# A change to a kernel

A Trainium2 kernel in raw Bass for eight cores. Each change is traced through the code before it is run; then its result is given, and at the end why.

## The inputs

From the reference program:

~~~python
kernel_name = 'mk_seq_postln_d1_jaxref_1024_49daa0'
def setup_inputs(seed: int = 0):
    np.random.seed(seed)
    _w = jnp.asarray
    def _L0_attn_setup():
        import jax, jax.numpy as jnp
        import numpy as np
        HEADS = 16
        EPS = 1e-06
        key = jax.random.key(seed)
        k0, k1, k2, k3, k4 = jax.random.split(key, 5)
        b, t, dim = (2, 2048, 1024)
        scale = 0.02
        return {'hidden_states': jax.random.normal(k0, (b, t, dim), dtype=jnp.float32), 'Wq': jax.random.normal(k1, (dim, dim), dtype=jnp.float32) * scale, 'Wk': jax.random.normal(k2, (dim, dim), dtype=jnp.float32) * scale, 'Wv': jax.random.normal(k3, (dim, dim), dtype=jnp.float32) * scale, 'Wo': jax.random.normal(k4, (dim, dim), dtype=jnp.float32) * scale}
    _L0_attn_in = _L0_attn_setup()
    def _L0_ffn_setup():
        import jax, jax.numpy as jnp
        import numpy as np
        B, S, IN, OUT = (4, 8192, 1024, 1024)
        EPS = 1e-06
        def _xla_quantized_matmul(x2d, weight_q, weight_scale):
            amax = jnp.max(jnp.abs(x2d), axis=-1, keepdims=True)
            x_scale = jnp.maximum(amax, EPS) / 127.0
            x_q = jnp.clip(jnp.round(x2d / x_scale), -128, 127).astype(jnp.int8)
            acc = jax.lax.dot_general(x_q, weight_q, (((1,), (1,)), ((), ())), preferred_element_type=jnp.int32)
            return acc.astype(jnp.float32) * x_scale * weight_scale[None, :]
        key = jax.random.key(seed)
        k1, k2, k3, k4 = jax.random.split(key, 4)
        x = jax.random.normal(k1, (B, S, IN), dtype=jnp.float32)
        weight_q = jax.random.randint(k2, (OUT, IN), -128, 128, dtype=jnp.int32).astype(jnp.int8)
        weight_scale = jax.random.uniform(k3, (OUT,), dtype=jnp.float32, minval=0.001, maxval=0.01)
        bias = jax.random.normal(k4, (OUT,), dtype=jnp.float32) * 0.01
        return {'x': x, 'weight_q': weight_q, 'weight_scale': weight_scale, 'bias': bias}
    _L0_ffn_in = _L0_ffn_setup()
    _d = {
        "L0_attn_hidden_states": _L0_attn_in["hidden_states"],
        "L0_attn_Wq": _L0_attn_in["Wq"],
        "L0_attn_Wk": _L0_attn_in["Wk"],
        "L0_attn_Wv": _L0_attn_in["Wv"],
        "L0_attn_Wo": _L0_attn_in["Wo"],
        "L0_ffn_weight_q": _L0_ffn_in["weight_q"],
        "L0_ffn_weight_scale": _L0_ffn_in["weight_scale"],
        "L0_ffn_bias": _L0_ffn_in["bias"],
    }
    _x0 = _d["L0_attn_hidden_states"]
    _d["L0_attn_hidden_states"] = jax.random.normal(jax.random.fold_in(jax.random.key(seed), 1), (8, 2048, 1024), dtype=_x0.dtype)
    del _x0
    return _d
~~~

## The kernel

This version passes the check below. Lines that stand in the diff are not repeated here, as marked.

~~~python
import contextlib
import numpy as np
import concourse.bass as bass
import concourse.mybir as mybir
from concourse.bass_utils import run_bass_kernel_spmd
F32 = mybir.dt.float32
F16 = mybir.dt.float16
I8 = mybir.dt.int8
AF = mybir.ActivationFunctionType
ALU = mybir.AluOpType
AX = mybir.AxisListType
NCORES = 8
T = 2048
D = 1024
H = 16
NT = T // 128
NCH = D // 128
NP = H // 2
QC = T // 512
RSQRT2 = 0.7071067811865476
QSCALE = 0.125
EPS_Z = 1e-6
EPS_LN = 1e-5
HMAGIC = 1536.0
# ... lines 25 to 31 stand in the diff
VB = 130
VROW = NP * VB
SUM_DOWN = 2.0 ** -11
class Sem:
    def __init__(self, handle, name):
        self.h = handle
        self.n = 0
        self.name = name
class Prog:
    ENGINES = ("sync", "gpsimd", "tensor", "scalar", "vector")
    def __init__(self, nc, stack):
        self.nc = nc
        self.stack = stack
        self.q = {e: [] for e in self.ENGINES}
        self.passed = {}
        self.done = {e: self.sem("done_" + e) for e in ("gpsimd", "tensor", "scalar", "vector")}
    def sem(self, name):
        return Sem(self.stack.enter_context(self.nc.semaphore(name)), name)
    def _queue(self, eng, fn, waits, sem, k):
        todo = []
        for tok in waits:
            if tok is None:
                continue
            s, v = tok
            key = (eng, s.name)
            if v <= 0 or self.passed.get(key, 0) >= v:
                continue
            self.passed[key] = v
            todo.append((s, v))
        self.q[eng].append((todo, fn, sem, k))
    def op(self, eng, fn, waits=(), inc=True):
        s = self.done[eng]
        self._queue(eng, fn, waits, s if inc else None, 1)
        if inc:
            s.n += 1
        return (s, s.n)
    def dma(self, eng, fn, sem, waits=()):
        self._queue(eng, fn, waits, sem, 16)
        sem.n += 16
        return (sem, sem.n)
    def emit(self):
        def play(eng, todo):
            for waits, fn, sem, k in todo:
                for s, v in waits:
                    eng.wait_ge(s.h, v)
                inst = fn(eng)
                if sem is not None:
                    inst.then_inc(sem.h, k)
        with self.nc.Block() as block:
            for name in self.ENGINES:
                todo = self.q[name]
                if not todo:
                    continue
                getattr(block, name)(lambda eng, todo=todo: play(eng, todo))
def build_nc():
    nc = bass.Bass("TRN2", target_bir_lowering=False,
                   dynamic_dma_scratch_size=4096)
    d_xtok = nc.dram_tensor("x_tok", [T, D], F32, kind="ExternalInput").ap()
    d_xT = nc.dram_tensor("xT", [QC, 128, NCH * 512], F32, kind="ExternalInput").ap()
    d_wq = nc.dram_tensor("wq", [NP, 128, D], F32, kind="ExternalInput").ap()
    d_wk = nc.dram_tensor("wk", [NP, 128, D], F32, kind="ExternalInput").ap()
    d_wv = nc.dram_tensor("wv", [2, 128, NCH * 512], F32, kind="ExternalInput").ap()
    d_wo = nc.dram_tensor("wo", [2, 128, NCH * 512], F32, kind="ExternalInput").ap()
    d_wf = nc.dram_tensor("wf", [2, 128, NCH * 512], I8, kind="ExternalInput").ap()
    d_wsb = nc.dram_tensor("wsb", [128, D], F32, kind="ExternalInput").ap()
# ... lines 97 to 103 stand in the diff
    def sb(name, cols, dt, at=None, parts=128):
        size = cols * {F32: 4, F16: 2, I8: 1}[dt]
        if at is None:
            at = place[0]
            place[0] += (size + 31) // 32 * 32
        return nc.alloc_sbuf_tensor_at(name, [parts, cols], dt, offset=at)
    kT = sb("kT", NP * T, F16)
    vx = sb("vx", NT * VROW, F16)
    qT = sb("qT", QRING * 512, F16)
    slot = [sb(f"slot{i}", NCH * 512, F16) for i in range(3)]
    wr = sb("wr", WRING * D, F16)
    wv = sb("wv_sb", 2 * NCH * 512, F16)
    wo = sb("wo_sb", 2 * NCH * 512, F16)
# ... lines 117 to 124 stand in the diff
    biasb = sb("biasb_sb", D, F32)
# ... lines 126 to 133 stand in the diff
    sel, fold, step = cst[:, 384:576], cst[:, 576:704], cst[:, 704:1216]
    x_slot = [1, 0, 2, 1]
    o_slot = [1, 0, 2, 0]
    assert place[0] <= nc.sbuf_usable_end, place[0]
    c_rs = consts[:, 0:1]
    c_eps = consts[:, 1:2]
    def st(i):
        return lambda a, b: stat[:, i * NT + a: i * NT + b]
    (S1a, S1b, SQ, MX, MN, M1, V1, MSQ, XS, RQ, S2, MM2, D1, S2a, S2b, SQ2) = [
        st(i) for i in range(16)]
    ps = [ctx.enter_context(nc.psum_tensor(f"ps{i}", [128, 1024], F32)) for i in range(2)]
    oab = ctx.enter_context(nc.psum_tensor("oab", [128, 1024], F32))
    fb = [ctx.enter_context(nc.psum_tensor(f"fb{i}", [128, 512], F32)) for i in range(2)]
    sem_c = {}
    tok_c = {}
    def load_c(name, dst, src):
        sem_c[name] = P.sem("c_" + name)
        tok_c[name] = P.dma("sync", lambda e: e.dma_start(dst[:, :], src), sem_c[name])
    load_c("cst", cst, d_cst)
    P.op("vector", lambda e: e.memset(consts[:, 0:1], RSQRT2), inc=False)
    P.op("vector", lambda e: e.memset(consts[:, 1:2], EPS_LN), inc=False)
    vx_ones = vx[:, :].rearrange("p (b g) -> p b g", g=VB)[:, :, 64:66]
    t_const = P.op("vector", lambda e: e.memset(vx_ones, 1.0))
    tok_x = {}
    def xs(c, fi, a=0, b=512):
        return slot[x_slot[c]][:, fi * 512 + a: fi * 512 + b]
    def load_x(c, pieces, waits=()):
        w = NCH // pieces
        for i in range(pieces):
            s = P.sem(f"x{c}_{i}")
            a, b = i * w * 512, (i + 1) * w * 512
            t = P.dma("gpsimd", lambda e, c=c, a=a, b=b: e.dma_start(
                slot[x_slot[c]][:, a:b], d_xT[c, :, a:b]), s, waits)
            for fi in range(i * w, (i + 1) * w):
                tok_x[(c, fi)] = t
    tok_w = {}
    ring_order = [(c, w, j) for c in range(QC) for w in ("wk", "wq") for j in range(NP)]
    ring_place = {key: i % WRING for i, key in enumerate(ring_order)}
    ring_used = {}
    ring_next = [0]
    sem_ring = [P.sem(f"ring{i}") for i in range(WRING)]
    def load_ring():
        i = ring_next[0]
        if i >= len(ring_order):
            return
        before = None
        if i >= WRING:
            before = ring_used.get(ring_order[i - WRING])
            if before is None:
                return
        ring_next[0] += 1
        c, w, j = ring_order[i]
        src = (d_wk if w == "wk" else d_wq)[j]
        k = i % WRING
        tok_w[ring_order[i]] = P.dma("gpsimd", lambda e: e.dma_start(
            wr[:, k * D:(k + 1) * D], src), sem_ring[k], [before])
    def load_w2(name, dst, src, half, pieces, waits=()):
        w = NCH // pieces
        for i in range(pieces):
            s = P.sem(f"{name}{half}_{i}")
            a, b = i * w * 512, (i + 1) * w * 512
            t = P.dma("gpsimd", lambda e, a=a, b=b: e.dma_start(
                dst[:, half * NCH * 512 + a: half * NCH * 512 + b], src[half, :, a:b]), s, waits)
            for fi in range(i * w, (i + 1) * w):
                tok_w[(name, half, fi)] = t
    load_ring()
    load_x(0, 4)
    for j in range(WRING - 1):
        load_ring()
    bank = {"n": 0, "free": [None, None]}
# ... lines 204 to 209 stand in the diff
        for i, (lhs, rhs, w) in enumerate(pairs):
            tok = P.op("tensor", lambda e, lhs=lhs, rhs=rhs, i=i: e.matmul(
                out, lhs, rhs, start=(i == 0), stop=(i == n - 1)),
                list(w) + (list(waits) if i == 0 else []), inc=(i == n - 1))
            if i == n - 1:
                box.append(tok)
            if i % per == per - 1:
                yield per
    evac_q = {}
    evac_k = {}
    evac_v = {}
    t_slast = {}
    t_xdone = {}
    def proj_qk(c, p, which):
        if which == "wq" and c * NP + p >= QRING:
            while t_slast.get(c * NP + p - QRING) is None:
                yield 0
        bk, bi, free = take()
        r = ring_place[(c, which, p)]
        pairs = []
        for fi in range(NCH):
            pairs.append((wr[:, r * D + fi * 128: r * D + (fi + 1) * 128], xs(c, fi),
                          [tok_x[(c, fi)], tok_w[(c, which, p)]]))
        box = []
        yield from mm8(bk[:, :], pairs, [free], box)
        ring_used[(c, which, p)] = box[0]
        t_xdone[c] = box[0]
        load_ring()
        if which == "wk":
            dst = kT[:, p * T + c * 512: p * T + (c + 1) * 512]
            tok = P.op("vector", lambda e: e.tensor_copy(dst, bk[:, :]), [box[0]])
            evac_k[(c, p)] = tok
        else:
            s = (c * NP + p) % QRING
            dst = qT[:, s * 512:(s + 1) * 512]
            tok = P.op("vector", lambda e: e.tensor_scalar(dst, bk[:, :], QSCALE, None, ALU.mult),
                       [box[0], t_slast.get(c * NP + p - QRING)])
            evac_q[(c, p)] = tok
        bank["free"][bi] = tok
    def proj_v(c, tt, half):
        kt = c * 4 + tt
        bk, bi, free = take()
        pairs = []
        for fi in range(NCH):
            pairs.append((xs(c, fi, tt * 128, (tt + 1) * 128),
                          wv[:, (half * NCH + fi) * 512:(half * NCH + fi + 1) * 512],
                          [tok_x[(c, fi)], tok_w[("wv", half, fi)]]))
        box = []
        yield from mm8(bk[:, :], pairs, [free], box)
        t_xdone[c] = box[0]
        base = kt * VROW + half * 4 * VB
        dst = vx[:, base: base + 4 * VB].rearrange("p (q g) -> p q g", g=VB)
        src = bk[:, :].rearrange("p (q a d) -> p q a d", a=2, d=64)
        P.op("vector", lambda e: e.tensor_copy(dst[:, :, 0:64], src[:, :, 0, :]), [box[0]], inc=False)
        tok = P.op("vector", lambda e: e.tensor_copy(dst[:, :, 66:130], src[:, :, 1, :]))
        evac_v[(c, tt, half)] = tok
        bank["free"][bi] = tok
    t_bs = {}
    def block_sums(c):
        for a, b in ((0, 3 * VB), (3 * VB, 6 * VB), (6 * VB, 8 * VB)):
            bk, bi, free = take()
            waits = [free, tok_c["cst"], t_const] + [evac_v[(c, tt, half)] for tt in range(4)
                                                     for half in range(2)]
            for j in range(4):
                kt = 4 * c + j
                tok = P.op("tensor", lambda e, j=j, kt=kt, bk=bk, a=a, b=b: e.matmul(
                    bk[:, 0:b - a], sel[:, 63 - j:191 - j], vx[:, kt * VROW + a: kt * VROW + b],
                    start=(j == 0), stop=(j == 3 and c == 0)), waits, inc=(j == 3 and c == 0))
                waits = []
                if j % 2:
                    yield 2
            if c:
                tok = P.op("tensor", lambda e, bk=bk, a=a, b=b: e.matmul(
                    bk[:, 0:b - a], fold, bs[(c - 1) % 2][:, a:b], start=False, stop=True),
                    [t_bs[c - 1]])
            dst = bs[c % 2]
            t = P.op("vector", lambda e, bk=bk, a=a, b=b: e.tensor_copy(dst[:, a:b], bk[:, 0:b - a]),
                     [tok, t_oconst.get(c - 2)])
            t = P.op("vector", lambda e, bk=bk, a=a, b=b: e.tensor_tensor(
                dst[64:128, a:b], bk[64:128, 0:b - a], dst[64:128, a:b], ALU.subtract), [t])
# ... lines 290 to 312 stand in the diff
        out.append(([(4 * c, 0, 512, 0)], 512, 128))
        out.append(([(4 * c + 2, 256, 256, 0)], 256, 128))
        out.append(([(4 * c + 3, 384, 128, 0), (4 * c + 1, 128, 384, 128)], 512, 256))
        return out
    gu = [0]
    def attention(c):
        seq = []
        for p in range(NP):
            tiles = u_tiles(c)
            for i, (subs, cols, diag) in enumerate(tiles):
                seq.append((p, i, len(tiles), subs, cols, diag, gu[0]))
                gu[0] += 1
        def scores(p, i, n, subs, cols, diag, g):
            pt = ps[g % 2]
            s = (c * NP + p) % QRING
            waits = [t_sq.get(g - 2), evac_q[(c, p)]]
            for k, (kt, qo, w, col) in enumerate(subs):
                waits.append(evac_k[(kt // 4, p)])
                for ab in range(2):
                    r = ab * 64
                    last = ab == 1 and k == len(subs) - 1
                    tok = P.op("tensor", lambda e, r=r, kt=kt, qo=qo, w=w, col=col, ab=ab: e.matmul(
                        pt[:, ab * 512 + col: ab * 512 + col + w],
                        kT[r:r + 64, p * T + kt * 128: p * T + (kt + 1) * 128],
                        qT[r:r + 64, s * 512 + qo: s * 512 + qo + w],
                        start=True, stop=True, tile_position=(r, 0)), waits, inc=last)
                    waits = []
            t_s[g] = tok
            if i == n - 1:
                t_slast[c * NP + p] = tok
            u = ub[g % NU]
            src = pt[:, :].rearrange("p (a w) -> p a w", a=2)[:, :, 0:cols]
            dst = u[:, :].rearrange("p (a w) -> p a w", a=2)[:, :, 0:cols]
            tok = P.op("scalar", lambda e: e.activation(dst, src, AF.Square, bias=c_rs, scale=RSQRT2),
                       [t_s[g], t_o.get(g - NU), t_const])
# ... lines 348 to 366 stand in the diff
                    last = ab == 1 and k == len(subs) - 1
                    tok = P.op("tensor", lambda e, base=base, qo=qo, w=w, col=col, ab=ab, k=k: e.matmul(
                        oab[:, ab * 512 + qo: ab * 512 + qo + w],
                        vx[:, base: base + 128],
                        u[:, ab * 512 + col: ab * 512 + col + w],
                        start=False, stop=(i == n - 1 and k == len(subs) - 1)),
                        waits + [evac_v[(kt // 4, kt % 4, p // 4)]], inc=last)
                    waits = []
            t_o[g] = tok
# ... lines 376 to 389 stand in the diff
                t = P.op("vector", lambda e: e.tensor_scalar(
# ... lines 391 to 397 stand in the diff
                    rzb[b][64:128, :], d_z[b, 512:1024][None, :].broadcast_to([64, 512])), sem_zb[b])
                def norm():
# ... lines 400 to 407 stand in the diff
            if j >= LOOK:
                outputs(*seq[j - LOOK])
            yield 1
    sem_xl = [P.sem(f"xl{i}") for i in range(NX1)]
    sem_ou = [P.sem(f"ou{i}") for i in range(NX1)]
    t_xl = {}
    t_out = {}
    t_x1 = {}
    t_sq1 = {}
    t_chain = {}
    t_xq = {}
    t_xqT = {}
    t_tr = {}
    t_r2 = {}
    t_ff = {}
    t_mm2 = {}
    t_odone = {}
    t_xb = {}
    t_junk = [None]
    quant = [0]
    def load_tile(t):
# ... lines 429 to 438 stand in the diff
            for p in range(NP):
                pairs.append((slot[o_slot[c]][:, p * 512 + tt * 128: p * 512 + (tt + 1) * 128],
                              wo[:, (half * NCH + p) * 512:(half * NCH + p + 1) * 512],
                              [t_norm[c * NP + p], tok_w[("wo", half, p)]]))
            box = []
            yield from mm8(bk[:, :], pairs, [free], box)
            t_odone[c] = box[0]
            acc = (S1a if half == 0 else S1b)(t, t + 1)
            xh = x1[b][:, half * 512:(half + 1) * 512]
# ... lines 448 to 461 stand in the diff
        t = V(lambda e: e.tensor_tensor(M1(a, b), S1a(a, b), S1b(a, b), ALU.add), [t_chain[t0 + 1]])
        t = V(lambda e: e.tensor_scalar(M1(a, b), M1(a, b), INV1024, None, ALU.mult), [t])
# ... lines 464 to 483 stand in the diff
            return
        quant[0] += 2
        for k in (t0, t0 + 1):
            bf = k % NX1
            t_xq[k] = P.op("vector", lambda e, k=k, bf=bf: e.tensor_scalar(
                xq[k % 2][:, :], x1[bf][:, :], S2(k, k + 1), MM2(k, k + 1), ALU.mult, ALU.add),
# ... lines 490 to 495 stand in the diff
        for j in range(NCH):
            tok = P.op("tensor", lambda e, j=j: e.transpose(
                pt[:, j * 128:(j + 1) * 128], xq[t % 2][:, j * 128:(j + 1) * 128], ident),
                waits, inc=(j == NCH - 1))
            waits = []
            if j % 4 == 3:
# ... lines 502 to 516 stand in the diff
            pairs = []
            for fi in range(NCH):
                pairs.append((xqT[t % 2][:, fi * 128:(fi + 1) * 128],
                              wf[:, (half * NCH + fi) * 512:(half * NCH + fi + 1) * 512],
                              [te, tok_w[("wf", half, fi)]]))
            box = []
            yield from mm8(bk[:, :], pairs, [free], box)
            t_ff[t] = box[0]
            xh = x1[b][:, half * 512:(half + 1) * 512]
            t1 = P.op("vector", lambda e, bk=bk, half=half: e.scalar_tensor_tensor(
                bk[:, :], bk[:, :], XS(t, t + 1), wsb[:, half * 512:(half + 1) * 512],
                ALU.mult, ALU.mult), [box[0], tok_c["wsb"]])
            acc = (S2a if half == 0 else S2b)(t, t + 1)
            tok = P.op("vector", lambda e, bk=bk, xh=xh, acc=acc: e.scalar_tensor_tensor(
# ... lines 531 to 540 stand in the diff
        t = V(lambda e: e.tensor_tensor(M1(a, b), S2a(a, b), S2b(a, b), ALU.add), [t_r2[t0 + 1]])
        t = V(lambda e: e.tensor_scalar(M1(a, b), M1(a, b), INV1024, None, ALU.mult), [t])
# ... lines 543 to 572 stand in the diff
            if kind == "K":
                yield from proj_qk(c, i, "wk")
            elif kind == "Q":
                yield from proj_qk(c, i, "wq")
            elif kind == "V":
                yield from proj_v(c, i % 4, i // 4)
            elif kind == "S":
                yield from block_sums(c)
# ... lines 581 to 587 stand in the diff
                yield from post(c - 1, [it])
    def drive(main, steps, fill, total):
# ... lines 590 to 596 stand in the diff
                if w is None:
                    live = False
                elif w == 0:
                    given += 0.01
# ... lines 601 to 649 stand in the diff
    return nc
_NC_CACHE = None
def kernel(L0_attn_hidden_states, L0_attn_Wq, L0_attn_Wk, L0_attn_Wv,
           L0_attn_Wo, L0_ffn_weight_q, L0_ffn_weight_scale, L0_ffn_bias):
    global _NC_CACHE
    hs = np.asarray(L0_attn_hidden_states, dtype=np.float32)
    assert hs.shape == (NCORES, T, D)
    def by_pairs(w):
        w = np.asarray(w, np.float32).T.reshape(NCH, 128, NP, 128)
        return np.ascontiguousarray(w.transpose(2, 1, 0, 3)).reshape(NP, 128, D)
    def by_halves(w, dt):
        w = np.asarray(w, dt).T.reshape(NCH, 128, 2, 512)
        return np.ascontiguousarray(w.transpose(2, 1, 0, 3)).reshape(2, 128, NCH * 512)
    wsb = np.ascontiguousarray(np.broadcast_to(
        np.asarray(L0_ffn_weight_scale, np.float32)[None, :], (128, D)))
    biasb = np.ascontiguousarray(np.broadcast_to(
        np.asarray(L0_ffn_bias, np.float32)[None, :], (128, D)))
    tri = np.triu(np.ones((128, 128), np.float16))
    tri2 = np.ascontiguousarray(np.concatenate([tri, tri], axis=1))
    identm = np.eye(128, dtype=np.float16)
    sel = np.zeros((128, 192), np.float16)
    sel[:, 64] = SUM_DOWN
    sel[:, 128] = SUM_DOWN
    fold = np.zeros((128, 128), np.float16)
    step = np.zeros((128, 512), np.float16)
    for r in (0, 64):
        fold[r:r + 5, 0] = 1.0
        fold[r:r + 5, 64] = 1.0
        step[r, :] = 0.5 / SUM_DOWN
        for i in range(1, 4):
            step[r + i, 128 * i:] = 0.5 / SUM_DOWN
    cst = np.ascontiguousarray(np.concatenate([tri2, identm, sel, fold, step], axis=1))
    if _NC_CACHE is None:
        _NC_CACHE = build_nc()
    nc = _NC_CACHE
    shared = {
        "wq": by_pairs(L0_attn_Wq), "wk": by_pairs(L0_attn_Wk),
        "wv": by_halves(L0_attn_Wv, np.float32), "wo": by_halves(L0_attn_Wo, np.float32),
        "wf": by_halves(L0_ffn_weight_q, np.int8), "wsb": wsb, "biasb": biasb,
        "cst": cst,
    }
    in_maps = []
    for i in range(NCORES):
        xt = hs[i].T.reshape(NCH, 128, QC, 512).transpose(2, 1, 0, 3)
        in_maps.append({
            "x_tok": np.ascontiguousarray(hs[i]),
            "xT": np.ascontiguousarray(xt).reshape(QC, 128, NCH * 512),
            **shared,
        })
    res = run_bass_kernel_spmd(nc, in_maps, core_ids=list(range(NCORES)))
    out = np.stack([res.results[i]["out"] for i in range(NCORES)], axis=0)
    return out.astype(np.float32)
~~~

## The check

Each version is built for the chip and then run in the instruction-level simulator with its race detector on. The run must end, and the outputs must be finite and agree with the reference within bounds. A version can fail by a data race, a semaphore race, a deadlock, NaN or inf, wrong values, a read of memory that it has not written, or a refusal by the build. The simulator fills memory that was never written with NaN and refuses most reads of bytes that still belong to an earlier tile.

## Change 1, to the kernel above

~~~diff
--- before.py
+++ after.py
@@ -25,7 +25,10 @@
 INV1024 = 1.0 / 1024.0
 INV127 = 1.0 / 127.0
 NU = 4
-LOOK = 2
+LOOK = 3
+NB = 6
+STEP_US = 0.86
+SLOT_US = 0.215
 QRING = 8
 NX1 = 4
 WRING = 7
@@ -97,7 +100,7 @@
     d_biasb = nc.dram_tensor("biasb", [128, D], F32, kind="ExternalInput").ap()
     d_cst = nc.dram_tensor("cst", [128, 1216], F16, kind="ExternalInput").ap()
     d_out = nc.dram_tensor("out", [T, D], F32, kind="ExternalOutput").ap()
-    d_z = nc.dram_tensor("zscr", [2, 1024], F32, kind="Internal").ap()
+    d_z = nc.dram_tensor("zscr", [NB, 1024], F32, kind="Internal").ap()
     ctx = contextlib.ExitStack()
     P = Prog(nc, ctx)
     place = [4224]
@@ -117,8 +120,9 @@
     wf = sb("wf_sb", 2 * NCH * 512, F16)
     x1 = [sb(f"x1{i}", D, F32) for i in range(NX1)]
     ub = [sb(f"u{i}", 1024, F16) for i in range(NU)]
-    osb = [sb(f"osb{i}", 1024, F32) for i in range(2)]
+    osb = [sb(f"osb{i}", 1024, F32) for i in range(2)] + x1
     rzb = [sb(f"rzb{i}", 512, F32) for i in range(2)]
+    rzb += [sb(f"rzb{i + 2}", 512, F32, at=place[0] + 2048 * i) for i in range(4)]
     xq = [sb(f"xq{i}", D, F16) for i in range(2)]
     xqT = [sb(f"xqT{i}", D, F16) for i in range(2)]
     wsb = sb("wsb_sb", D, F32)
@@ -126,8 +130,8 @@
     bs = [sb(f"bs{i}", VROW, F16) for i in range(2)]
     cst = sb("cst_sb", 1216, F16)
     consts = sb("consts", 8, F32)
-    zg = [sb(f"zg{i}", 16, F32, parts=64) for i in range(2)]
-    rz = [sb(f"rz{i}", 16, F32, parts=64) for i in range(2)]
+    zg = [sb(f"zg{i}", 16, F32, parts=64) for i in range(NB)]
+    rz = [sb(f"rz{i}", 16, F32, parts=64) for i in range(NB)]
     stat = sb("stat", 16 * NT, F32)
     junk = sb("junk", D, I8)
     tri2, ident = cst[:, 0:256], cst[:, 256:384]
@@ -204,6 +208,7 @@
     def take():
         i = bank["n"] % 2
         bank["n"] += 1
+        run_until(lambda: not callable(bank["free"][i]))
         return fb[i], i, bank["free"][i]
     def mm8(out, pairs, waits, box, per=2):
         n = len(pairs)
@@ -290,23 +295,30 @@
             bank["free"][bi] = t
         t_bs[c] = t
     t_oconst = {}
-    clock = {"step": 0}
+    clock = {"now": 0.0, "n": 0}
     later = []
-    def at_step(n, fn):
-        later.append((clock["step"] + n, fn))
-    def run_later(force=False):
-        while later and (force or later[0][0] <= clock["step"]):
-            later.pop(0)[1]()
+    def at(delay, fn):
+        later.append((clock["now"] + delay, clock["n"], fn))
+        clock["n"] += 1
+        later.sort(key=lambda x: x[:2])
+    def run_later():
+        while later and later[0][0] <= clock["now"]:
+            later.pop(0)[2]()
+    def run_until(there):
+        while not there():
+            clock["now"] = max(clock["now"], later[0][0])
+            later.pop(0)[2]()
     t_u = {}
     t_sq = {}
     t_o = {}
     t_s = {}
-    t_oev = [None]
+    t_oev = [None, None]
+    t_buf = {}
     t_norm = {}
-    sem_zg = [P.sem(f"zg{i}") for i in range(2)]
-    sem_zs = [P.sem(f"zs{i}") for i in range(2)]
-    sem_zb = [P.sem(f"zb{i}") for i in range(2)]
-    sem_mv = [P.sem(f"mv{i}") for i in range(2)]
+    sem_zg = [P.sem(f"zg{i}") for i in range(NB)]
+    sem_zs = [P.sem(f"zs{i}") for i in range(NB)]
+    sem_zb = [P.sem(f"zb{i}") for i in range(NB)]
+    sem_mv = [P.sem(f"mv{i}") for i in range(NB)]
     t_ofree = {}
     def u_tiles(c):
         out = [([(kt, 0, 512, 0)], 512, 0) for kt in range(4 * c)]
@@ -348,19 +360,23 @@
             t_sq[g] = tok
             if diag:
                 ud = u[:, :].rearrange("p (a w) -> p a w", a=2)[:, :, 0:diag]
-                tok = P.op("vector", lambda e: e.scalar_tensor_tensor(
-                    ud, ud, 0.5, tri2[:, None, 0:diag].broadcast_to([128, 2, diag]),
-                    ALU.add, ALU.mult), [t_sq[g], tok_c["cst"]])
-            t_u[g] = tok
+                def mask():
+                    t_u[g] = P.op("vector", lambda e: e.scalar_tensor_tensor(
+                        ud, ud, 0.5, tri2[:, None, 0:diag].broadcast_to([128, 2, diag]),
+                        ALU.add, ALU.mult), [t_sq[g], tok_c["cst"]])
+                at(1.0, mask)
+            else:
+                t_u[g] = tok
         def outputs(p, i, n, subs, cols, diag, g):
             u = ub[g % NU]
+            run_until(lambda: g in t_u)
             waits = [t_u[g]]
             if i == 0:
                 for ab in range(2):
                     base = p * VB + ab * 2
                     t_oconst[c] = P.op("tensor", lambda e, ab=ab, base=base: e.matmul(
                         oab[:, ab * 512: ab * 512 + 512], bs[c % 2][:, base: base + 128], step,
-                        start=True, stop=False), [t_oev[0], t_bs[c], t_const])
+                        start=True, stop=False), [t_oev[ab], t_bs[c], t_const])
             for k, (kt, qo, w, col) in enumerate(subs):
                 for ab in range(2):
                     base = kt * VROW + p * VB + ab * 2
@@ -376,14 +392,20 @@
             if i == n - 1:
                 finish(c * NP + p, p, tok)
         def finish(k, p, tok):
-            b = k % 2
-            tok = P.op("scalar", lambda e: e.copy(osb[b][:, :], oab[:, :]),
-                       [tok, t_norm.get(k - 2)])
-            t_oev[0] = tok
+            b = k % (NB if c == 0 else 2)
+            before = t_buf.get(b)
+            if before:
+                run_until(lambda: before[0] in t_norm)
+                before = t_norm[before[0]]
+            t_buf[b] = (k,)
+            t_oev[0] = P.op("scalar", lambda e: e.copy(osb[b][:, 0:512], oab[:, 0:512]),
+                            [tok, before])
+            t_oev[1] = P.op("vector", lambda e: e.tensor_copy(osb[b][:, 512:1024], oab[:, 512:1024]),
+                            [tok, before])
             P.dma("sync", lambda e: e.dma_start(zg[b][0:32, :], osb[b][64:65, 0:512]),
-                  sem_zg[b], [tok, t_norm.get(k - 2)])
+                  sem_zg[b], [t_oev[0], before])
             tz = P.dma("sync", lambda e: e.dma_start(zg[b][32:64, :], osb[b][62:63, 512:1024]),
-                       sem_zg[b])
+                       sem_zg[b], [t_oev[1]])
             tm = P.dma("sync", lambda e: e.dma_start(
                 osb[b][64:128, 0:512], osb[b][64:128, 512:1024]), sem_mv[b], [tz])
             def invert():
@@ -391,7 +413,7 @@
                     zg[b][:, :], zg[b][:, :], EPS_Z, None, ALU.add), [tz])
                 t = P.op("vector", lambda e: e.reciprocal(rz[b][:, :], zg[b][:, :]), [t])
                 ts = P.dma("sync", lambda e: e.dma_start(d_z[b], rz[b][:, :]), sem_zs[b],
-                           [t, t_norm.get(k - 2)])
+                           [t, before])
                 P.dma("sync", lambda e: e.dma_start(
                     rzb[b][0:64, :], d_z[b, 0:512][None, :].broadcast_to([64, 512])), sem_zb[b], [ts])
                 tb = P.dma("sync", lambda e: e.dma_start(
@@ -400,8 +422,8 @@
                     t_norm[k] = P.op("vector", lambda e: e.tensor_tensor(
                         slot[o_slot[c]][:, p * 512:(p + 1) * 512], osb[b][:, 0:512], rzb[b][:, :],
                         ALU.mult), [tb, tm, t_ofree[c]])
-                at_step(4 if c else 3, norm)
-            at_step(4 if c else 2, invert)
+                at(10.0 if c == 0 else 7.0, norm)
+            at(10.0 if c == 0 else 5.5, invert)
         for j in range(len(seq) + LOOK):
             if j < len(seq):
                 scores(*seq[j])
@@ -429,10 +451,13 @@
         b = t % NX1
         t_xl[t] = P.dma("gpsimd", lambda e: e.dma_start(
             x1[b][:, :], d_xtok[t * 128:(t + 1) * 128, :]), sem_xl[b],
-            [t_out.get(t - NX1)])
+            [t_out.get(t - NX1), t_norm[t + 2] if t < NX1 else None])
     def out_proj(t):
         c, tt = t // 4, t % 4
         b = t % NX1
+        run_until(lambda: all(c * NP + p in t_norm for p in range(NP)))
+        if t not in t_xl:
+            load_tile(t)
         for half in range(2):
             bk, bi, free = take()
             pairs = []
@@ -448,14 +473,16 @@
             tok = P.op("vector", lambda e, bk=bk, xh=xh, acc=acc: e.scalar_tensor_tensor(
                 xh, bk[:, :], 1.0, xh, ALU.mult, ALU.add, accum_out=acc), [box[0], t_xl[t]])
             bank["free"][bi] = tok
-        t_x1[t] = tok
-        t_sq1[t] = P.op("scalar", lambda e: e.activation(
-            junk[:, :], x1[b][:, :], AF.Square, accum_out=SQ(t, t + 1)),
-            [tok, t_junk[0]])
-        t_junk[0] = t_sq1[t]
         P.op("vector", lambda e: e.reduce_max(MX(t, t + 1), x1[b][:, :], AX.X), [tok], inc=False)
-        t_mn = P.op("vector", lambda e: e.tensor_reduce(MN(t, t + 1), x1[b][:, :], AX.X, ALU.min))
-        t_chain[t] = t_mn
+        t_chain[t] = P.op("vector", lambda e: e.tensor_reduce(
+            MN(t, t + 1), x1[b][:, :], AX.X, ALU.min))
+        def square():
+            t_sq1[t] = P.op("scalar", lambda e: e.activation(
+                junk[:, :], x1[b][:, :], AF.Square, accum_out=SQ(t, t + 1)), [tok, t_junk[0]])
+            t_junk[0] = t_sq1[t]
+            if t % 2:
+                at(3.5, lambda: chain1(t - 1))
+        at(1.2, square)
     def chain1(t0):
         a, b = t0, t0 + 2
         V = lambda fn, w: P.op("vector", fn, w)
@@ -464,20 +491,25 @@
         t = V(lambda e: e.tensor_tensor(MSQ(a, b), M1(a, b), M1(a, b), ALU.mult), [t])
         t = V(lambda e: e.scalar_tensor_tensor(V1(a, b), SQ(a, b), INV1024, MSQ(a, b),
                                                ALU.mult, ALU.subtract), [t, t_sq1[t0 + 1]])
-        ts = P.op("scalar", lambda e: e.activation(V1(a, b), V1(a, b), AF.Sqrt, bias=c_eps), [t])
+        tv = t
         t = V(lambda e: e.tensor_tensor(MX(a, b), MX(a, b), M1(a, b), ALU.subtract), [])
         t = V(lambda e: e.tensor_tensor(D1(a, b), M1(a, b), MN(a, b), ALU.subtract), [t])
         t = V(lambda e: e.tensor_tensor(MX(a, b), MX(a, b), D1(a, b), ALU.max), [t])
-        yield 0
-        t = V(lambda e: e.reciprocal(V1(a, b), V1(a, b)), [ts, t])
-        t = V(lambda e: e.tensor_tensor(XS(a, b), MX(a, b), V1(a, b), ALU.mult), [t])
-        t = V(lambda e: e.tensor_scalar(XS(a, b), XS(a, b), 1e-6, INV127, ALU.max, ALU.mult), [t])
-        t = V(lambda e: e.reciprocal(RQ(a, b), XS(a, b)), [t])
-        t = V(lambda e: e.tensor_tensor(S2(a, b), V1(a, b), RQ(a, b), ALU.mult), [t])
-        t = V(lambda e: e.tensor_tensor(MM2(a, b), M1(a, b), S2(a, b), ALU.mult), [t])
-        t = V(lambda e: e.tensor_scalar(MM2(a, b), MM2(a, b), -1.0, HMAGIC, ALU.mult, ALU.add), [t])
-        t_mm2[t0] = t
-        quantize()
+        def root():
+            ts = P.op("scalar", lambda e: e.activation(
+                V1(a, b), V1(a, b), AF.Sqrt, bias=c_eps), [tv])
+            at(1.8, lambda: scales(ts, t))
+        def scales(ts, t):
+            t = V(lambda e: e.reciprocal(V1(a, b), V1(a, b)), [ts, t])
+            t = V(lambda e: e.tensor_tensor(XS(a, b), MX(a, b), V1(a, b), ALU.mult), [t])
+            t = V(lambda e: e.tensor_scalar(XS(a, b), XS(a, b), 1e-6, INV127, ALU.max, ALU.mult), [t])
+            t = V(lambda e: e.reciprocal(RQ(a, b), XS(a, b)), [t])
+            t = V(lambda e: e.tensor_tensor(S2(a, b), V1(a, b), RQ(a, b), ALU.mult), [t])
+            t = V(lambda e: e.tensor_tensor(MM2(a, b), M1(a, b), S2(a, b), ALU.mult), [t])
+            t_mm2[t0] = V(lambda e: e.tensor_scalar(
+                MM2(a, b), MM2(a, b), -1.0, HMAGIC, ALU.mult, ALU.add), [t])
+            quantize()
+        at(1.5, root)
     def quantize():
         t0 = quant[0]
         if t0 not in t_mm2 or (t0 > 0 and t0 - 1 not in t_tr):
@@ -490,6 +522,7 @@
                 [t_mm2[t0], t_tr.get(k - 2)])
     def turn(t):
         b = t % NX1
+        run_until(lambda: t in t_xq)
         bk, bi, free = take()
         pt = bk[:, :].bitcast(F16)
         waits = [free, t_xq[t], tok_c["cst"]]
@@ -502,15 +535,19 @@
                 yield 1
         t_tr[t] = tok
         quantize()
-        te = P.op("scalar", lambda e: e.activation(xqT[t % 2][:, :], pt, AF.Copy, bias=-HMAGIC),
-                  [tok, t_ff.get(t - 2)])
-        bank["free"][bi] = te
-        t_xqT[t] = te
+        before = t_ff.get(t - 2)
+        def back():
+            t_xqT[t] = P.op("scalar", lambda e: e.activation(xqT[t % 2][:, :], pt, AF.Copy, bias=-HMAGIC),
+                            [tok, before])
+            bank["free"][bi] = t_xqT[t]
+        bank["free"][bi] = back
+        at(0.5, back)
         t_xb[t] = P.op("vector", lambda e: e.scalar_tensor_tensor(
             x1[b][:, :], x1[b][:, :], V1(t, t + 1), biasb[:, :], ALU.mult, ALU.add),
             [t_xq[t], tok_c["biasb"]])
     def ffn(t):
         b = t % NX1
+        run_until(lambda: t in t_xqT)
         te = t_xqT[t]
         for half in range(2):
             bk, bi, free = take()
@@ -531,10 +568,13 @@
                 xh, bk[:, :], 1.0, xh, ALU.mult, ALU.add, accum_out=acc), [t1, t_xb[t]])
             bank["free"][bi] = tok
         t_r2[t] = tok
-        t_sq1[(t, 2)] = P.op("scalar", lambda e: e.activation(
-            junk[:, :], x1[b][:, :], AF.Square, accum_out=SQ2(t, t + 1)),
-            [tok, t_junk[0]])
-        t_junk[0] = t_sq1[(t, 2)]
+        def square():
+            t_sq1[(t, 2)] = P.op("scalar", lambda e: e.activation(
+                junk[:, :], x1[b][:, :], AF.Square, accum_out=SQ2(t, t + 1)), [tok, t_junk[0]])
+            t_junk[0] = t_sq1[(t, 2)]
+            if t % 2:
+                at(2.5, lambda: chain2(t - 1))
+        at(1.8, square)
     def chain2(t0):
         a, b = t0, t0 + 2
         V = lambda fn, w: P.op("vector", fn, w)
@@ -543,30 +583,31 @@
         t = V(lambda e: e.tensor_tensor(MSQ(a, b), M1(a, b), M1(a, b), ALU.mult), [t])
         t = V(lambda e: e.scalar_tensor_tensor(D1(a, b), SQ2(a, b), INV1024, MSQ(a, b),
                                                ALU.mult, ALU.subtract), [t, t_sq1[(t0 + 1, 2)]])
-        ts = P.op("scalar", lambda e: e.activation(D1(a, b), D1(a, b), AF.Sqrt, bias=c_eps), [t])
-        yield 0
-        t = V(lambda e: e.reciprocal(D1(a, b), D1(a, b)), [ts])
-        for k in (t0, t0 + 1):
-            bf = k % NX1
-            tf = P.op("vector", lambda e, k=k, bf=bf: e.tensor_scalar(
-                x1[bf][:, :], x1[bf][:, :], M1(k, k + 1), D1(k, k + 1), ALU.subtract, ALU.mult),
-                [t])
-            t_out[k] = P.dma("sync", lambda e, k=k, bf=bf: e.dma_start(
-                d_out[k * 128:(k + 1) * 128, :], x1[bf][:, :]), sem_ou[bf], [tf])
+        tv = t
+        def root():
+            ts = P.op("scalar", lambda e: e.activation(
+                D1(a, b), D1(a, b), AF.Sqrt, bias=c_eps), [tv])
+            at(1.0, lambda: final(ts))
+        def final(ts):
+            t = V(lambda e: e.reciprocal(D1(a, b), D1(a, b)), [ts])
+            for k in (t0, t0 + 1):
+                bf = k % NX1
+                tf = P.op("vector", lambda e, k=k, bf=bf: e.tensor_scalar(
+                    x1[bf][:, :], x1[bf][:, :], M1(k, k + 1), D1(k, k + 1), ALU.subtract, ALU.mult),
+                    [t])
+                t_out[k] = P.dma("sync", lambda e, k=k, bf=bf: e.dma_start(
+                    d_out[k * 128:(k + 1) * 128, :], x1[bf][:, :]), sem_ou[bf], [tf])
+        at(0.9, root)
     def post(c, items):
         for it in items:
             kind, i = it[0], int(it[1])
             t = 4 * c + i
             if kind == "a":
                 yield from out_proj(t)
-            elif kind == "c":
-                yield from chain1(4 * c + 2 * i)
             elif kind == "t":
                 yield from turn(t)
             elif kind == "f":
                 yield from ffn(t)
-            elif kind == "d":
-                yield from chain2(4 * c + 2 * i)
     def proj(c, items):
         for it in items:
             kind, i = it[0], int(it[1])
@@ -581,7 +622,13 @@
     def phase(c, order):
         for it in order.split():
             if it[0] == "X":
-                load_x(c + 2, 4, [t_odone[c - 1]])
+                load_x(int(it[1]), 2, [t_odone[c - 1] if c else None])
+            elif it[0] == "O":
+                load_w2("wo", wo, d_wo, int(it[1]), 2)
+            elif it[0] == "W":
+                load_w2("wf", wf, d_wf, int(it[1]), 1)
+            elif it[0] == "T":
+                load_tile(4 * c - 4 + int(it[1]))
             elif it[0].isupper():
                 yield from proj(min(c + 1, QC - 1), [it])
             else:
@@ -590,7 +637,7 @@
         given = 0.0
         live = True
         for i, _ in enumerate(main):
-            clock["step"] += 1
+            clock["now"] += STEP_US
             run_later()
             while live and given < total * (i + 1) / steps:
                 w = next(fill, None)
@@ -601,49 +648,38 @@
                     break
                 else:
                     given += w
-        for w in fill:
-            pass
+                    clock["now"] += SLOT_US * w
+                    run_later()
+        drain_fill(fill)
     def drain_fill(fill):
         for w in fill:
-            clock["step"] += 1
+            clock["now"] += SLOT_US * w
             run_later()
     for half in range(2):
         load_w2("wv", wv, d_wv, half, 4)
-    for _ in proj(0, ["K%d" % i for i in range(8)] + ["Q%d" % i for i in range(8)]
-                  + ["V%d" % i for i in range(8)] + ["S0"]):
-        pass
+    drain_fill(proj(0, "K0 K1 K2 K3 K4 K5 K6 V0 V1 V2 V3".split()))
     load_x(1, 4)
+    drain_fill(proj(0, "V4 V5 V6 V7 S0 K7 Q0 Q1 Q2 Q3 Q4 Q5 Q6 Q7".split()))
     load_c("wsb", wsb, d_wsb)
     load_c("biasb", biasb, d_biasb)
-    for half in range(2):
-        load_w2("wo", wo, d_wo, half, 2)
-    load_x(2, 2)
-    for half in range(2):
-        load_w2("wf", wf, d_wf, half, 2)
     orders = [
-        "K0 K1 K2 K3 K4 K5 K6 K7 V0 V1 V2 V3 V4 V5 V6 V7 S0 Q0 Q1 Q2 Q3 Q4 Q5 Q6 Q7",
-        "K0 K1 K2 K3 a0 K4 a1 c0 K5 a2 t0 K6 a3 X0 t1 c1 K7 f0 V0 f1 d0 V1 t2 V2 t3 V3 f2 V4 f3 d1 "
-        "V5 V6 V7 S0 Q0 Q1 Q2 Q3 Q4 Q5 Q6 Q7",
-        "K0 K1 K2 K3 a0 K4 a1 c0 K5 a2 t0 K6 a3 t1 c1 K7 f0 V0 f1 d0 V1 t2 V2 t3 V3 f2 V4 f3 d1 "
-        "V5 V6 V7 S0 Q0 Q1",
-        "Q2 Q3 a0 a1 c0 Q4 a2 t0 Q5 t1 Q6 f0 Q7 a3 c1 f1 d0 t2 t3",
+        "K0 K1 X2 K2 K3 K4 K5 O0 K6 K7 V0 V1 V2 V3 O1 V4 V5 V6 V7 S0 Q0 Q1 Q2 Q3 Q4 Q5 Q6 Q7",
+        "T0 T1 K0 K1 T2 T3 K2 W0 W1 K3 a0 a1 K4 K5 a2 a3 X3 K6 K7 t0 V0 t1 f0 V1 f1 V2 V3 t2 V4 t3 f2 "
+        "V5 f3 V6 V7 S0 Q0 Q1 Q2 Q3 Q4 Q5 Q6 Q7",
+        "T0 T1 K0 K1 T2 T3 K2 K3 a0 a1 K4 K5 a2 a3 K6 K7 t0 V0 t1 f0 V1 f1 V2 V3 t2 V4 t3 f2 "
+        "V5 f3 V6 V7 S0 Q0 Q1",
+        "T0 T1 T2 T3 Q2 Q3 a0 a1 Q4 a2 Q5 a3 Q6 t0 Q7 t1 f0 f1 t2 t3",
     ]
-    cost = {"K": 8, "Q": 8, "V": 8, "S": 12, "X": 0, "a": 16, "t": 2, "f": 16, "c": 0, "d": 0}
+    cost = {"K": 8, "Q": 8, "V": 8, "S": 12, "a": 16, "t": 2, "f": 16}
     t_ofree[0] = t_xdone[0]
     for c in range(QC):
         if c:
-            for t in range(4 * c - 4, 4 * c):
-                load_tile(t)
             t_ofree[c] = t_xdone[c] if c < QC - 1 else t_odone[1]
-        total = sum(cost[it[0]] for it in orders[c].split())
+        total = sum(cost.get(it[0], 0) for it in orders[c].split())
         drive(attention(c), NP * (4 * c + 3) + LOOK, phase(c, orders[c]), total)
-    drain_fill(post(2, ["f2", "f3", "d1"]))
-    run_later(force=True)
-    run_later(force=True)
-    for t in range(12, 16):
-        load_tile(t)
-    drain_fill(post(3, ["a0", "a1", "c0", "a2", "a3", "c1", "t0", "t1", "f0", "f1", "d0",
-                        "t2", "t3", "f2", "f3", "d1"]))
+    drain_fill(post(2, ["f2", "f3"]))
+    drain_fill(post(3, ["a0", "a1", "a2", "a3", "t0", "t1", "f0", "f1", "t2", "t3", "f2", "f3"]))
+    run_until(lambda: not later)
     P.q["sync"].append(([t_out[k] for k in range(NT - NX1, NT)], lambda e: e.nop(), None, 0))
     P.emit()
     ctx.close()
~~~

### Trace

1. Hunks in order.
- Constants: LOOK 2 to 3, new NB=6, STEP_US, SLOT_US.
- `d_z` grows to [6,1024].
- `osb` gains the four `x1` buffers; `rzb` gains four tiles at `place[0]+2048*i`.
- `zg`, `rz` become six each.
- `take` gains `run_until`; the step clock becomes a time queue `later`.
- `t_oev` is split per half; the sems zg/zs/zb/mv become six each.
- `mask`, `square`, `root`, `scales`, `final`, `back` are deferred.
- `finish` uses `b = k % (NB if c == 0 else 2)` and splits the `oab` evacuation.
- `load_tile` adds a wait on `t_norm[t + 2]`; `out_proj` may load its own tile.
- `phase` gains O, W, T items; orders, `drive` and tail are rewritten.

2. Space, in bytes. 4224 + kT 32768 + vx 33280 + qT 8192 + slots 24576 + wr 14336 + wv/wo/wf 49152 = 166528. Adding x1 16384, ub 8192, osb 8192, rzb 4096, xq+xqT 8192, wsb+biasb 8192 gives 219776. Adding bs 4160, cst 2432, consts 32, zg 384, rz 384, stat 1024, junk 1024 gives 229216. The Trainium skill's SBUF page gives 224 KiB = 229376 per partition, and the start at 4224 already leaves the scratch below. This leaves 160 bytes, if `sbuf_usable_end` is the full 224 KiB; its value is not printed.

3. Overlay. `at` is given, so `place[0]` stays put; `rzb[2..5]` cover `xq[0]`, `xq[1]`, `xqT[0]`, `xqT[1]`, each 1024*2 = 512*4 = 2048 bytes. Can xq be written while norm(2..5) still needs its bytes? `xq` is first written by `quantize`, which needs `t_mm2[0]`, whose chain starts at out_proj matmuls waiting on `t_norm[c*NP+p]` for all eight p. xqT is written after transposes that wait on `t_xq`. Closed by those waits. Whether `alloc_sbuf_tensor_at` objects to overlap is unseen.

4. Buffers in chunk 0. k=0..7 give b=0,1,2,3,4,5,0,1. x1[0..3] serve k=2..5, and tile t waits on `t_norm[t+2]`: 0→2, 3→5. Norm waits on tb and tm; tm waited on tz=32, which counts both zg reads. So every access to osb[b] precedes norm's completion. k=6 takes `t_buf[0]=(0,)` and forces norm(0); k=8 (c=1, b=0) takes (6,), k=9 takes (7,). The match is right.

5. `t_norm[t + 2]` is a plain dict read: can T3 meet a KeyError? Phase 0 has 27 steps, 204 units, so 0.86+1.62=2.48 us per step. finish(5) runs at j=20, 49.7 us; invert near 60, norm near 70 to 71. Phase 0 ends near 67. In phase 1 (59 steps, 340 units) K0 and K1 are 16 units, so T3 comes in the third step, near 73. T0 and T1 need norm(2) and norm(3), near 47 and 55; T2 needs norm(4), near 62. All present, the tightest by about 2 us.

6. Split evacuation. Scalar reads bank 0 of `oab`, vector bank 1, both waiting on `tok`, the last matmul. Next constants wait on `t_oev[ab]` bank by bank. TensorE may write bank 0 while vector reads bank 1; the PSUM page confines collisions to one bank. zg DMA 1 waits on t_oev[0], DMA 2 on t_oev[1]; the move DMA waits on tz after both, before overwriting row 64.

7. LOOK=3 with NU=4. scores(g) writes u[g%4] and waits on `t_o.get(g-4)`; outputs(g-4) was issued at iteration g-1, so it exists. The mask may be late, but `run_until(lambda: g in t_u)` emits it before outputs. ps waits on t_sq(g-2), which stays immediate.

8. Deferred `back`. The bank stays callable until `back` runs, and `take` runs the queue until then. Is `before = t_ff.get(t-2)` set? Order "t0 V0 t1 f0 V1 f1 V2 V3 t2 V4 t3": f0 precedes t2, f1 precedes t3. In phase 3, f0 f1 precede t2 t3, and f2 f3 drain before chunk 3's turns. Set each time.

9. Deferred squares. x1[b] is next written by `t_xb`, which waits on `t_xq`; t_xq waits on t_mm2, built on V1, which waited for `t_sq1[t0+1]`. Scalar is FIFO, so t0's square is covered too. The second square is covered by `final`, behind ts. `root` captures `tv`, the V1 write, and the MX/D1 work does not touch V1; `scales` waits on both tokens.

10. `t_out.get(t - NX1)` returns None silently if `final` is late. From ffn's end to final is 1.8+2.5+0.9+1.0=6.2 us. Phase 1 leaves 92 units after f3, phase 2 leaves 44, each 20 us or more with steps. Tail: out_proj(12) forces norm(31), at least 12.5 us after the last finish, past final(8). f3 of chunk 2 ends about 6.9 us into the drain, so final(10) falls near 13.1; a0 and a1 add 6.9 us more before a2 loads tile 14. All four tokens exist.

11. Slots. X3 overwrites slot 1 after a3, waiting on `t_odone[0]`. X2 fills fresh slot 2. Norm of chunk 3 writes slot 0 after `t_odone[1]`. load_x(1) fills fresh slot 0.

12. Phase 3 Q order: 152 units over 123 steps, 1.24 per step. `evac_q[(3,p)]` is needed at j=15p. Q4 ends at 56 units, step 46 against 60; Q5 80, step 65 against 75; Q6 104, i=84 against 90; Q7 114, step 93 against 105. No KeyError. Ring order K then Q is kept in each chunk, including K7 after S0, so load_ring's WRING=7 distance holds.

13. Queues. Every wait names a token already issued in Python order, so in-order queues admit no cycle. `run_until` on an empty list would raise, but each caller waits on an item already scheduled: norm through invert, t_xq through square and chain1. Deferred functions never call take. Weights: O0/O1 precede a0, W0/W1 precede f0. The chains no longer yield 0.

14. Weighing: no unordered access found. The riskiest new access is the DMA into x1[3] at T3, closed by `t_norm[t + 2] if t < NX1`. Remaining doubts are the 160-byte margin, the overlapping allocation and the short time margin of step 5. The forecast is a pass.

Verdict before the run: it passes the check (chance of passing: 83 in 100).

### Result

The version passed the check. It also gave the right result on a Trainium2 chip.

## Why change 1 passed

A near version failed with a data race:

~~~text
RaceCondition: Single-core race (core 0)
READ(slot1_47) without proper synchronization with prior op WRITE(slot1_47) that updates x3_0 to 16, but this READ only waited on x3_0 >= 0. The prior op is SDMA packets on SWDGE queue 0 (qPoolDynamic) engines 0,1,2,3,4,5,6,7,8,9,10,11,12,13,14,15 (#71 on engine 0).
Prior Instruction I-603 :  PL DMACopy out=[dt.float16@slot1_47_set:[[4096, 128], [1, 2048]]] in=[dt.float32@xT_set+1572864:[[4096, 128], [1, 2048]]] queue=qPoolDynamic mode=Copy oob_is_err=True cce_op=AluOpType.bypass single_packet=False ant_dge_precooked=False  update:S[x3_0]+=16
[cut]
~~~

From that version to this one:

~~~diff
--- before.py
+++ after.py
@@ -665,5 +665,5 @@
     orders = [
         "K0 K1 X2 K2 K3 K4 K5 O0 K6 K7 V0 V1 V2 V3 O1 V4 V5 V6 V7 S0 Q0 Q1 Q2 Q3 Q4 Q5 Q6 Q7",
-        "T0 T1 K0 K1 T2 T3 K2 W0 W1 K3 a0 a1 X3 K4 K5 a2 a3 K6 K7 t0 V0 t1 f0 V1 f1 V2 V3 t2 V4 t3 f2 "
+        "T0 T1 K0 K1 T2 T3 K2 W0 W1 K3 a0 a1 K4 K5 a2 a3 X3 K6 K7 t0 V0 t1 f0 V1 f1 V2 V3 t2 V4 t3 f2 "
         "V5 f3 V6 V7 S0 Q0 Q1 Q2 Q3 Q4 Q5 Q6 Q7",
         "T0 T1 K0 K1 T2 T3 K2 K3 a0 a1 K4 K5 a2 a3 K6 K7 t0 V0 t1 f0 V1 f1 V2 V3 t2 V4 t3 f2 "
~~~

`slot[1]` has three uses in turn: `x_slot[0]` is 1, so chunk 0's input lies there first; `o_slot[0]` is 1, so chunk 0's normalised attention output lies there next; and `x_slot[3]` is 1, so X3 loads chunk 3's input over it. The only guard is `load_x(int(it[1]), 2, [t_odone[c - 1] if c else None])`. `t_odone[0]` holds the token of the latest `out_proj` half already traced, so its meaning depends on where X3 stands in the order string. Here X3 follows a3, and the DMA waits for the last matmul that reads the slot.

In the near version X3 stood after a1. Its DMA then waited only for a1, while a2 and a3 still had to read `slot[o_slot[c]]`. Those matmuls wait on the bank's `free` token, on `t_norm` and on `tok_w[("wo", half, p)]`, never on `x3_0`. The message fits: the write is I-603, with source offset 1572864 = 3 * 128 * 4096, which is xT chunk 3, and 2048 columns, the first of two pieces. The unordered reader is likely an a2 matmul; the message does not name it. The rule comes from the message (a read must be ordered with the earlier write), and the token's meaning comes from the code.

The trace in hindsight. The forecast was right. Step 11 decided it: "X3 overwrites slot 1 after a3, waiting on t_odone[0]", which is exactly what the near version lacked, though the step did not say that the token is only the latest one traced. The 229216 bytes and 160-byte margin, the 73 us against 70 to 71, and the Q counts 56, 80, 104 and 114 all recount. Step 14 ranked the x1[3] load as riskiest; it is closed by `t_norm[t + 2]`, but the near failure lay at slot 1. The pass settles the doubts about the unprinted `sbuf_usable_end` and the overlapping `at=` allocation in steps 2 and 3.

To carry over. When a load that reuses a buffer is moved in an issue order and waits on a "latest token" entry, list every reader of the old contents and check that the last one is traced before the load takes its token.
